# A change to a kernel

A Trainium2 kernel in raw Bass. Each change is traced through the code before it is run; then its result is given, and at the end why.

## The inputs

From the reference program:

~~~python
kernel_name = 'mk_prb_d1_jaxref_r8_3a9162'
~~~

The reference program's inputs, by name, type and shape:

~~~text
L0_attn_x: float32 [8, 512, 128]
L0_attn_norm_w: float32 [128]
L0_attn_in_proj_w: float32 [512, 128]
L0_attn_conv_w: float32 [256, 1, 4]
L0_attn_conv_b: float32 [256]
L0_attn_x_proj_w: float32 [40, 256]
L0_attn_dt_proj_w: float32 [256, 8]
L0_attn_dt_proj_b: float32 [256]
L0_attn_A_log: float32 [256, 16]
L0_attn_D_param: float32 [256]
L0_attn_out_proj_w: float32 [128, 256]
L0_ffn_w_router: float32 [8, 128]
L0_ffn_w_gate: float32 [8, 128, 352]
L0_ffn_w_up: float32 [8, 128, 352]
L0_ffn_w_down: float32 [8, 352, 128]
~~~

## The kernel

This version passes the check below. Parts that the changes do not touch are left out, as marked.

~~~python
import numpy as np
import concourse.bass as bass
from concourse import mybir
from contextlib import ExitStack
FP32 = mybir.dt.float32
BF16 = mybir.dt.bfloat16
ALU = mybir.AluOpType
ACT = mybir.ActivationFunctionType
AX = mybir.AxisListType
def build(nc, x, norm_w, w_in, conv_w, conv_b, x_proj, x_proj_r, dt_proj, dt_b, a_log, d_par, w_out,
          w_router, w_gate, w_up, w_down, ident, rank8, before, steps, pick, x_slots, y_slots, out):
    P = 128
    NB, T, H = 8, 512, 128
    TT = T // P
    NT = NB * TT
    NH = 2
    C = NH * P
    S = 16
    K = conv_w.shape[0]
    R = dt_proj.shape[0]
    E, F = w_gate.shape[0], w_gate.shape[2]
    FC = [(f, min(128, F - f)) for f in range(0, F, 128)]
    NJ = 72
    assert NJ * P >= 2 * NT * P + E * (P - 1) and x_slots.shape[0] == (NJ + 1) * P
    MB = NJ // (NB - 2)
    KB = 96
    ND = 4
    NG = 4
    LN_EPS = 1e-5
    RMS_EPS = float(np.finfo(np.float32).eps)
    ST_LN, ST_RMS, ST_NORM, ST_TOP, ST_SEL, ST_SLOT, ST_TILE = 7, 15, 20, 33, 34, 55, 59
    ctx = ExitStack()
    with ctx:
        def sb(name, shape, dt=FP32):
            return ctx.enter_context(nc.sbuf_tensor(name, shape, dt))
        def sem(name):
            return ctx.enter_context(nc.semaphore(name))
        id_sb = sb("id_sb", [P, P])
# ... lines 39 to 43 left out
        xp_sb = sb("xp_sb", [P, NH, R + 2 * S])
# ... lines 45 to 53 left out
        wu_sb = sb("wu_sb", [P, E, F])
        wd_sb = sb("wd_sb", [P, E, 3, H])
        x_sb = sb("x_sb", [P, NT, H])
        stat = sb("stat", [P, NT, 6])
        tmp = [sb(f"tmp{i}", [P, NT]) for i in range(4)]
        mean = sb("mean", [P, NT])
        rstd = sb("rstd", [P, NT])
        rms = sb("rms", [P, NT])
        xn_all = sb("xn_all", [P, NT, H])
        before_sb = sb("before_sb", [P, P])
        ones_sb = sb("ones_sb", [P, P])
        steps_sb = sb("steps_sb", [P, NT + NJ])
        zero_sb = sb("zero_sb", [P, NT])
        xhT = sb("xhT", [P, NB, T + K - 1])
# ... lines 68 to 77 left out
        tsum = sb("tsum", [1, NJ])
        texp = sb("texp", [1, NJ], mybir.dt.int32)
        acc = x_sb
        xs = [sb(f"xs{i}", [P, H]) for i in range(2)]
        xT = [sb(f"xT{i}", [P, P]) for i in range(2)]
        th = sb("th", [P, F])
        ga = sb("ga", [P, F])
        hid = sb("hid", [P, F])
        hidT = sb("hidT", [P, len(FC), P])
        ys = [sb(f"ys{i}", [P, H]) for i in range(2)]
        u_sb = [sb(f"u_sb{i}", [P, NH, T]) for i in range(2)]
        zs_sb = sb("zs_sb", [P, NH, T])
        delta = [sb(f"delta{i}", [P, NH, T]) for i in range(2)]
        du = [sb(f"du{i}", [P, NH, T]) for i in range(2)]
        b_row = [sb(f"b_row{i}", [KB, T], BF16) for i in range(2)]
        b_rem = sb("b_rem", [KB, T])
        b_mid = sb("b_mid", [KB, T], BF16)
        b_all = sb("b_all", [P, 2, T])
        pick_sb = sb("pick_sb", [KB, S])
        pick_bf = sb("pick_bf", [KB, S, P], BF16)
        xb_sb = sb("xb_sb", [P, NH, KB])
        bc_sb = [sb(f"bc_sb{i}", [P, TT, 2 * S]) for i in range(2)]
# ... lines 100 to 120 left out
        bank = [ctx.enter_context(nc.psum_tensor(f"bank{i}", [P, 512], FP32)) for i in range(8)]
        DBU = bank[0:2]
        HT = [bank[2 + q][:, :].rearrange("p (a c) -> p a c", a=2) for q in range(2)]
        YB = bank[2:4]
        FB = bank[4:6]
        GB, UB = bank[6], bank[7]
        XB = bank[1]
        XO = len(FC) * P
        TB = (bank[0:2], bank[6:8])
        names = """in_small in_taps in_x0 in_x1 in_x2 in_x3 in_moe fill w_scaled ones xn_c rk_mm scat xs_in0 xs_in1 xt_mm xt_rdy th_rdy ga_rdy hid_rdy hq_mm hq_rdy dn_mm ys_rdy ys_out0 ys_out1 gat0 gat1 gat2 gat3 comb dbuT_a sp_corr a_ready stats_bn st rms_rt xn_w xh_w xn_pe xnT_a xnT_c xh_pe xhT_c
                   lgmm lg_c rt exp_rt rt_p x_pad acc_w g_mm u_mm
                   bb_mm bb_cp dbu_p pick_rdy pick_dve br_mm br_hi br_rem br_mid br_rdy dbu_rdy da_rdy h_rdy ht_rdy y_acc
                   xc_mm u_rdy v_mm v_out bc_mm bc_rdy z_mm z_rdy sp_exp sp_ln
                   sp_rem sp_w z_th wdt_mm wdt_rdy delta_rdy du_rdy dut_mm dut_rdy yb_mm g_sum g_rdy o_mm o_rdy o_out pool_go""".split()
        s = {k: sem(k) for k in names}
        BEGIN = {"o_mm": 1, "hid_rdy": 1, "hq_rdy": 1, "dn_mm": 1, "u_mm": 1, "ga_rdy": 1, "hq_mm": 1, "ys_rdy": 1,
                 "ys_out0": 16, "ys_out1": 16, "xh_pe": 2, "xn_pe": 2, "xnT_a": 2, "xhT_c": 2, "lgmm": 2 * TT, "bb_cp": 2, "dbu_p": 4}
        def begin(eng, *mine):
            for name in mine:
                eng.sem_inc(s[name], BEGIN[name])
        def wait(eng, name, val):
            val = val + BEGIN.get(name, 0)
            if isinstance(val, int) and val <= 0:
                return
            eng.wait_ge(s[name], val)
        MOE = [k for k in range(S) if k % 4 != 3]
        assert len(MOE) == MB and MB % 2 == 0
        def tile_of(b, k):
            return (b - 1) * MB + sum(m < k for m in MOE)
        def par_of(k):
            return sum(m < k for m in MOE) % 2
        def half_of(b, k):
            return (b - 1) * (MB // 2) + sum(m < k for m in MOE) // 2
        MSTEPS = (NB - 2) * S
        Z_STEP = {8: 1, 9: 0}
        block = ctx.enter_context(nc.Block())
        x_v = x.rearrange("(n p) h -> p n h", p=P)
        out_v = out.rearrange("(n p) h -> p n h", p=P)
        SMALL = 16 * 16
        NX, XT = 4, NT // 4
        zblk = g_sb[:, 0, 0:P]
        @block.sync
        def _(sp):
# ... lines 164 to 166 left out
            sp.wait_ge(s["ones"], 3)
            sp.wait_ge(s["in_small"], SMALL)
            sp.wait_ge(s[f"in_x{NX - 1}"], 16)
            sp.dma_start(x_slots.rearrange("(p a) h -> p (a h)", p=P).rearrange("p (r c) -> p r c", c=P),
                         zblk[:, :].unsqueeze(1).to_broadcast([P, NJ + 1, P])).then_inc(s["fill"], 16)
            sp.dma_start(wg_sb[:, :, :], w_gate.rearrange("e h f -> h e f")).then_inc(s["in_moe"], 16)
            sp.dma_start(wu_sb[:, :, :], w_up.rearrange("e h f -> h e f")).then_inc(s["in_moe"], 16)
            for c, (f0, fn) in enumerate(FC):
                sp.dma_start(wd_sb[0:fn, :, c, :], w_down[:, f0:f0 + fn, :].rearrange("e f h -> f e h")).then_inc(s["in_moe"], 16)
            def load(j, q):
                wait(sp, "xt_mm", j - 1)
                sp.dma_start(xs[q][:, :], x_slots[bass.ds(j * P, P), :]).then_inc(s[f"xs_in{q}"], 16)
            def store(j, q):
                wait(sp, "ys_rdy", j + 1)
                sp.dma_start(y_slots[bass.ds(j * P, P), :], ys[q][:, :]).then_inc(s[f"ys_out{q}"], 16)
            sp.wait_ge(s["scat"], 16 * 2 * NT)
            load(0, 0)
            load(1, 1)
            with sp.Fori(1, NJ // 2) as i:
                load(2 * i, 0)
                store(2 * i - 2, 0)
                load(2 * i + 1, 1)
                store(2 * i - 1, 1)
            load(NJ, 0)
            store(NJ - 2, 0)
            store(NJ - 1, 1)
            for b in range(NB):
                if b < NB - 1:
                    sp.wait_ge(s["comb"], 2 * TT * (b + 1))
                else:
                    sp.wait_ge(s["o_rdy"], NB)
                sp.dma_start(out_v[:, b * TT:(b + 1) * TT, :], acc[:, b * TT:(b + 1) * TT, :]).then_inc(s["o_out"], 16)
            sp.wait_ge(s["o_out"], 16 * NB)
        def remainder(eng, ops, b):
            eng.wait_ge(s["sp_corr"], b + 1)
            ops.tensor_tensor(sp_m[:, :, :], sp_m[:, :, :], sp_y[:, :, :], ALU.subtract).then_inc(s["sp_rem"], 1)
        def softplus(eng, ops, b, q):
            eng.wait_ge(s["sp_rem"], b + 1)
            eng.wait_ge(s["sp_ln"], b + 1)
            wait(eng, "da_rdy", 2 * S * (b - 1))
            ops.tensor_tensor(delta[q][:, :, :], sp_l[:, :, :], sp_m[:, :, :], ALU.add).then_inc(s["delta_rdy"], 1)
        def input_scale(eng, ops, b, q):
            eng.wait_ge(s["delta_rdy"], b + 1)
            if not isinstance(b, int):
                eng.wait_ge(s["dut_mm"], 2)
            ops.tensor_tensor(du[q][:, :, :], delta[q][:, :, :], u_sb[q][:, :, :], ALU.mult).then_inc(s["du_rdy"], 1)
        @block.scalar
        def _(act):
# ... lines 215 to 227 left out
            def turned(b, q):
                bn, bh = TB[q]
                wait(act, "xn_pe", b + 1)
                wait(act, "lgmm", TT * (b - 1))
                nc.scalar.activation(xnT_st[q], bn[:, :], ACT.Copy).then_inc(s["xnT_a"], 1)
                wait(act, "xh_pe", b + 1)
                nc.scalar.activation(xhT[:, bass.ds(b, 1), K - 1:], bh[:, :], ACT.Copy).then_inc(s["xhT_c"], 1)
# ... lines 235 to 243 left out
            def decay(b, q, k, halves=(0, 1)):
                n = b * S + k
                for hf in halves:
                    wait(act, "h_rdy", 2 * (n - ND) + hf + 1)
                    if k == 0 and hf == 0:
                        act.wait_ge(s["delta_rdy"], b + 1)
                    nc.scalar.activation(da[k % ND][:, hf, :], delta[q][:, hf, :], ACT.Exp,
                                         scale=a_sb[:, hf, k:k + 1]).then_inc(s["da_rdy"], 1)
            def scaled(b, k):
                q = b % 2
                if b == 0:
                    wait(act, "dbu_rdy", 2 * (k - 1))
                    if k == 0:
                        act.wait_ge(s["dut_rdy"], 2)
                elif k < 4:
                    act.wait_ge(s["h_rdy"], 2 * (b * S + k - 1))
                    act.wait_ge(s["dut_rdy"], 4)
                else:
                    act.wait_ge(s["dbu_rdy"], 2 * (S + k - 3))
                for t in range(TT):
                    last = nc.scalar.activation(dbuT[k % 2][:, t, :], duT[:, t, :], ACT.Copy,
                                                scale=bc_sb[q][:, t, k:k + 1])
                last.then_inc(s["dbuT_a"], 1)
            def input_turned(i):
                for c in range(2):
                    act.wait_ge(s["dut_mm"], 2 * i + c + 1)
                    nc.scalar.activation(duT[:, 2 * c:2 * c + 2, :], FB[1 - c][:, :].rearrange("p (a c) -> p a c", a=2),
                                         ACT.Copy).then_inc(s["dut_rdy"], 1)
            def b_copy(b, k):
                m = (b - 1) * S + k
                act.wait_ge(s["bb_mm"], m + 1)
                wait(act, "dbu_p", 2 * (m - 1))
                nc.scalar.activation(b_all[:, k % 2, :], DBU[0][:, :], ACT.Copy).then_inc(s["bb_cp"], 1)
            def step(b, q, k, more, moe, edge):
                ahead = (b, q, k + 2) if k + 2 < S else (b + 1, 1 - q, k + 2 - S) if more else None
                if not edge:
                    b_copy(ahead[0], ahead[2])
                if moe and k in MOE:
                    slots_out(b, k)
                if ahead:
                    decay(*ahead)
                if edge and k == 0 and not more:
                    wait(act, "dbu_p", 2 * (MSTEPS + 2))
                    input_turned(1)
                if edge and k + 1 < S and (more or k > 0):
                    scaled(b, k + 1)
                if k in Z_STEP:
                    z_gate(b, k)
                if moe:
                    experts_out(b, k)
                if more:
                    front(b + 1, 1 - q, k)
            def z_gate(b, k):
                i, hf = k - 8, Z_STEP[k]
                if i == 0:
                    wait(act, "g_rdy", 2 * b)
                act.wait_ge(s["z_mm"], 2 * b + i + 1)
                nc.scalar.activation(zs_sb[:, hf, :], FB[hf][:, :], ACT.Tanh, scale=0.5).then_inc(s["z_th"], 1)
            def slots_out(b, k):
                j, q = tile_of(b, k) + 1, 1 - par_of(k)
                act.wait_ge(s["xt_mm"], j + 1)
                nc.scalar.activation(xT[q][:, :], XB[:, XO:XO + P], ACT.Copy).then_inc(s["xt_rdy"], 1)
            def experts_out(b, k):
                j, here, prev = tile_of(b, k), k in MOE, k - 1 in MOE
                if here:
                    act.wait_ge(s["g_mm"], j + 1)
                    wait(act, "ga_rdy", j)
                    nc.scalar.activation(th[:, :], GB[:, 0:F], ACT.Tanh, scale=0.5).then_inc(s["th_rdy"], 1)
                if prev:
                    wait(act, "hq_mm", j)
                    wait(act, "dn_mm", j - 1)
                    nc.scalar.activation(hidT[:, :, :].rearrange("p c t -> p (c t)"), XB[:, 0:len(FC) * P],
                                         ACT.Copy).then_inc(s["hq_rdy"], 1)
                    q = par_of(k - 1)
                    wait(act, "dn_mm", j)
                    wait(act, f"ys_out{q}", 16 * half_of(b, k - 1))
                    nc.scalar.activation(ys[q][:, :], XB[:, 0:H], ACT.Copy).then_inc(s["ys_rdy"], 1)
            def front(b, q, k):
                if k == 3:
                    wait(act, "g_sum", 2 * (b - 1))
                    wait(act, "du_rdy", b - 1)
                    for hf in range(NH):
                        act.wait_ge(s["xc_mm"], 2 * b + hf + 1)
                        nc.scalar.activation(u_sb[q][:, hf, :], FB[hf][:, :], ACT.Silu,
                                             bias=cb_sb[:, hf:hf + 1]).then_inc(s["u_rdy"], 1)
                if k in (5, 6):
                    hf = k - 5
                    if hf == 0:
                        wait(act, "delta_rdy", b)
                    act.wait_ge(s["v_mm"], 2 * b + hf + 1)
                    nc.scalar.activation(sp_m[:, hf, :], FB[hf][:, :], ACT.Relu, bias=dtb_sb[:, hf:hf + 1])
                    nc.scalar.activation(sp_y[:, hf, :], FB[hf][:, :], ACT.Abs,
                                         bias=dtb_sb[:, hf:hf + 1]).then_inc(s["v_out"], 1)
                    act.wait_ge(s["v_out"], 2 * b + hf + 1)
                    nc.scalar.activation(sp_y[:, hf, :], sp_y[:, hf, :], ACT.Exp, scale=-1.0).then_inc(s["sp_exp"], 1)
                if k == 7:
                    act.wait_ge(s["bc_mm"], b + 1)
                    nc.scalar.activation(bc_sb[q][:, :, :], FB[0][:, 0:TT * 2 * S].rearrange("p (t c) -> p t c", t=TT),
                                         ACT.Copy).then_inc(s["bc_rdy"], 1)
                    act.wait_ge(s["sp_w"], b + 1)
                    nc.scalar.activation(sp_l[:, :, :], sp_d[:, :, :], ACT.Ln).then_inc(s["sp_ln"], 1)
                if k == 11:
                    act.wait_ge(s["br_mm"], b)
                    nc.scalar.activation(b_row[q][:, :], FB[0][0:KB, :], ACT.Copy).then_inc(s["br_hi"], 1)
                if k == 13:
                    act.wait_ge(s["br_rem"], b)
                    nc.scalar.activation(b_row[q][32:64, :], b_rem[32:64, :], ACT.Copy)
                    nc.scalar.activation(b_mid[64:96, :], b_rem[64:96, :], ACT.Copy).then_inc(s["br_mid"], 1)
            for k in range(9):
                front(0, 0, k)
            input_turned(0)
            decay(0, 0, 0)
            decay(0, 0, 1)
            scaled(0, 0)
            for k in range(S):
                step(0, 0, k, True, False, True)
            act.wait_ge(s["xt_mm"], 1)
            nc.scalar.activation(xT[0][:, :], XB[:, XO:XO + P], ACT.Copy).then_inc(s["xt_rdy"], 1)
            b_copy(1, 0)
# ... lines 363 to 371 left out
        def _(pool):
            begin(pool, "dbu_p")
            with nc.allow_non_contiguous_dma(reason="taps over all partitions"):
                pool.dma_start(cw_sb[:, :, :].rearrange("p k c -> p (k c)"),
                               conv_w.rearrange("(a k) c -> a (k c)", a=1).to_broadcast([P, K * C])).then_inc(s["in_taps"], 16)
            nc.gpsimd.memset(xhT[:, :, 0:K - 1], 0.0).then_inc(s["x_pad"], 1)
            nc.gpsimd.memset(xb_sb[:, :, :], 0.0).then_inc(s["pick_rdy"], 1)
            nc.gpsimd.memset(ones_sb[:, :], 1.0).then_inc(s["ones"], 1)
            nc.gpsimd.memset(zero_sb[:, :], 0.0).then_inc(s["ones"], 1)
            nc.gpsimd.memset(zblk, 0.0).then_inc(s["ones"], 1)
            pool.wait_ge(s["in_small"], SMALL)
            pool.wait_ge(s["in_taps"], 16)
            pool.wait_ge(s["a_ready"], 1)
            nc.gpsimd.tensor_scalar(a_sb[:, :, :], a_sb[:, :, :], -1.0, 1.0, ALU.mult, ALU.mult).then_inc(s["w_scaled"], 1)
            nc.gpsimd.tensor_scalar(wz_sb[:, :], win_sb[:, C:2 * C], nw_sb[:, 0:1], 1.0, ALU.mult, ALU.mult).then_inc(s["w_scaled"], 1)
            nc.gpsimd.tensor_scalar(wo_sb[:, :, :], wo_sb[:, :, :], 0.5, 1.0, ALU.mult, ALU.mult).then_inc(s["w_scaled"], 1)
            nc.gpsimd.tensor_scalar(wk_sb[:, 0, :], win_sb[:, 0:C], nw_sb[:, 0:1], 1.0, ALU.mult, ALU.mult).then_inc(s["w_scaled"], 1)
            pool.wait_ge(s["w_scaled"], 4)
            for k in range(K - 1, -1, -1):
                nc.gpsimd.tensor_tensor(wk_sb[:, k, :], wk_sb[:, 0, :], cw_sb[:, k, :], ALU.mult).then_inc(s["w_scaled"], 1)
            pool.wait_ge(s["pick_rdy"], 1)
            for i in range(3):
                nc.gpsimd.tensor_copy(xb_sb[:, :, i * 32:i * 32 + S], xp_sb[:, :, R:R + S]).then_inc(s["pick_rdy"], 1)
            with pool.Fori(0, NB) as b:
                pool.wait_ge(s["xn_w"], b * TT + TT)
                nc.gpsimd.tensor_tensor(acc[:, bass.ds(b * TT, TT), :], x_sb[:, bass.ds(b * TT, TT), :],
                                        xn_all[:, bass.ds(b * TT, TT), :], ALU.add).then_inc(s["acc_w"], 1)
            def scaled(b, q, k):
                m, n = (b - 1) * S + k, b * S + k
                if k == 0:
                    pool.wait_ge(s["du_rdy"], b + 1)
                wait(pool, "bb_cp", m + 1)
                pool.wait_ge(s["h_rdy"], 2 * (n - 1))
                for hf in range(NH):
                    nc.gpsimd.tensor_tensor(dbu[k % 2][:, hf, :], du[q][:, hf, :], b_all[:, k % 2, :],
                                            ALU.mult).then_inc(s["dbu_p"], 1)
            def step(b, q, k, more, back, edge):
                if not edge:
                    if k + 1 < S:
                        scaled(b, q, k + 1)
                    else:
                        scaled(b + 1, 1 - q, 0)
                elif not more and k == 0:
                    scaled(b, q, 1)
                if back and k == 2:
                    gate(b - 1, 1 - q)
                if more:
                    front(b + 1, 1 - q, k)
            def gate(b, q):
                for hf in range(NH):
                    pool.wait_ge(s["g_sum"], 2 * b + hf + 1)
                    if hf == 0:
                        pool.wait_ge(s["z_rdy"], 2 * b + 2)
                    nc.gpsimd.tensor_tensor(g_sb[:, hf, :], g_sb[:, hf, :], zs_sb[:, hf, :], ALU.mult).then_inc(s["g_rdy"], 1)
            def front(b, q, k):
                if k == 9:
                    remainder(pool, nc.gpsimd, b)
                if k == 10:
                    softplus(pool, nc.gpsimd, b, q)
                if k == 11:
                    input_scale(pool, nc.gpsimd, b, q)
            def scatter(n0, n1):
                for n in range(n0, n1):
                    for c in range(2):
                        nc.gpsimd.indirect_dma_start(x_slots, bass.IndirectOffsetOnAxis(ap=slot[:, c, n:n + 1], axis=0),
                                                     xn_all[:, n, :], None).then_inc(s["scat"], 16)
            def gather(n):
                wait(pool, "comb", 2 * (n - NG + 1))
                for c in range(2):
                    nc.gpsimd.indirect_dma_start(yg[:, n % NG, c, :], None, y_slots,
                                                 bass.IndirectOffsetOnAxis(ap=slot[:, c, n:n + 1], axis=0)).then_inc(s[f"gat{n % NG}"], 16)
# ... lines 443 to 461 left out
        def _(dve):
            begin(dve, "hid_rdy", "ga_rdy")
            cnt = [0]
            def st(ins):
                cnt[0] += 1
                ins.then_inc(s["st"], 1)
                dve.wait_ge(s["st"], cnt[0])
# ... lines 469 to 475 left out
            def inverse_root(dst, roots):
                dve.wait_ge(s["rms_rt"], roots)
                st(nc.vector.reciprocal(dst[:, :], root[:, :]))
                st(nc.vector.tensor_tensor(a[:, :], dst[:, :], dst[:, :], ALU.mult))
                st(nc.vector.tensor_tensor(a[:, :], a[:, :], v1[:, :], ALU.mult))
                st(nc.vector.tensor_scalar(a[:, :], a[:, :], -0.5, 1.5, ALU.mult, ALU.add))
                st(nc.vector.tensor_tensor(dst[:, :], dst[:, :], a[:, :], ALU.mult))
# ... lines 483 to 511 left out
            nc.vector.tensor_copy(pick_bf[:, :, :], pick_sb[:, :].unsqueeze(2).to_broadcast([KB, S, P])).then_inc(s["pick_dve"], 1)
# ... lines 513 to 595 left out
            def skip(b, q):
                wait(dve, "o_mm", b)
                for hf in range(NH):
                    dve.wait_ge(s["yb_mm"], 2 * b + hf + 1)
                    nc.vector.scalar_tensor_tensor(g_sb[:, hf, :], u_sb[q][:, hf, :], d_sb[:, hf:hf + 1], YB[hf][:, :],
                                                   ALU.mult, ALU.add).then_inc(s["g_sum"], 1)
            def store(b):
                wait(dve, "o_mm", b + 1)
                a_b = acc[:, bass.ds(b * TT, TT), :]
                nc.vector.tensor_tensor(a_b, GB[:, :].rearrange("p (t c) -> p t c", t=TT), a_b,
                                        ALU.add).then_inc(s["o_rdy"], 1)
            def experts(b, k):
                j = tile_of(b, k)
                dve.wait_ge(s["th_rdy"], j + 1)
                wait(dve, "hid_rdy", j)
                nc.vector.scalar_tensor_tensor(ga[:, :], th[:, :], 1.0, GB[:, 0:F], ALU.add, ALU.mult).then_inc(s["ga_rdy"], 1)
                wait(dve, "ga_rdy", j + 1)
                wait(dve, "u_mm", j + 1)
                wait(dve, "hq_mm", j)
                nc.vector.tensor_tensor(hid[:, :], ga[:, :], UB[:, 0:F], ALU.mult).then_inc(s["hid_rdy"], 1)
            def combine(n):
                dve.wait_ge(s[f"gat{n % NG}"], 32 * (n // NG + 1))
                if n < NT - TT:
                    dve.wait_ge(s["o_rdy"], n // TT + 1)
                for c, p in enumerate((p1, p2)):
                    if c:
                        dve.wait_ge(s["comb"], 2 * n + 1)
                    nc.vector.scalar_tensor_tensor(acc[:, n, :], yg[:, n % NG, c, :], p[:, n:n + 1], acc[:, n, :],
                                                   ALU.mult, ALU.add).then_inc(s["comb"], 1)
            def soft(b):
                dve.wait_ge(s["sp_exp"], 2 * b + 2)
                nc.vector.tensor_scalar(sp_d[:, :, :], sp_y[:, :, :], 1.0, None, ALU.add).then_inc(s["sp_w"], 1)
                dve.wait_ge(s["sp_w"], b + 1)
                nc.vector.scalar_tensor_tensor(sp_y[:, :, :], sp_d[:, :, :], -1.0, sp_y[:, :, :], ALU.add,
                                               ALU.subtract).then_inc(s["sp_corr"], 1)
            def step(b, q, k, more, back, moe):
                scans(b, k)
                if back and k == 1:
                    skip(b - 1, 1 - q)
                if back and k == 4:
                    store(b - 1)
                if k > 0:
                    sums(b, q, k - 1)
                elif back:
                    sums(b - 1, 1 - q, S - 1)
                if moe and k in MOE:
                    experts(b, k)
                if more and k == 7:
                    soft(b + 1)
                if k in Z_STEP:
                    z_gate(b, k)
                if more and k in (12, 13):
                    b_rest(b + 1, 1 - q, k)
                if isinstance(b, int) and b == 0:
                    if k == 9:
                        remainder(dve, nc.vector, 1)
                    if k == 10:
                        softplus(dve, nc.vector, 1, 1)
                    if k == 11:
                        input_scale(dve, nc.vector, 1, 1)
                if not more and k > 0:
                    combine(2 * k - 2)
                    combine(2 * k - 1)
            def b_rest(b, q, k):
                if k == 12:
                    dve.wait_ge(s["br_hi"], b)
                    nc.vector.tensor_tensor(b_rem[:, :], FB[0][0:KB, :], b_row[q][:, :], ALU.subtract).then_inc(s["br_rem"], 1)
                else:
                    dve.wait_ge(s["br_mid"], b)
                    nc.vector.tensor_tensor(b_row[q][64:96, :], b_rem[64:96, :], b_mid[64:96, :],
                                            ALU.subtract).then_inc(s["br_rdy"], 1)
            def z_gate(b, k):
                i, hf = k - 8, Z_STEP[k]
                dve.wait_ge(s["z_th"], 2 * b + i + 1)
                nc.vector.scalar_tensor_tensor(zs_sb[:, hf, :], zs_sb[:, hf, :], 1.0, FB[hf][:, :], ALU.add,
                                               ALU.mult).then_inc(s["z_rdy"], 1)
            soft(0)
            remainder(dve, nc.vector, 0)
# ... lines 674 to 691 left out
        def _(pe):
            begin(pe, "o_mm", "dn_mm", "u_mm", "hq_mm", "xh_pe", "xn_pe", "lgmm")
            MM = nc.tensor.matmul
# ... lines 695 to 731 left out
            def b_spread(b, q, k):
                m = (b - 1) * S + k
                if k == 0:
                    pe.wait_ge(s["br_rdy"], b)
                wait(pe, "bb_cp", m)
                MM(DBU[0][:, :], pick_bf[:, k, :], b_row[q][:, :], start=True, stop=True).then_inc(s["bb_mm"], 1)
# ... lines 738 to 748 left out
            def h_turn(b, k, parts=(0, 1)):
                n = b * S + k
                pe.wait_ge(s["h_rdy"], 2 * n + 2)
                if k == 0:
                    wait(pe, "g_sum", 2 * b)
                for i in parts:
                    wait(pe, "y_acc", TT * (n - 1) + 2 * i + 2)
                    for t in (2 * i, 2 * i + 1):
                        for hf in range(NH):
                            last = nc.tensor.transpose(HT[i][:, t % 2, hf * P:(hf + 1) * P], h_sb[k % 2][:, hf, t * P:(t + 1) * P], id_sb[:, :])
                    last.then_inc(s["ht_rdy"], 1)
            TAPS = {0: ((0, 0), (0, 1), (0, 2)), 1: ((0, 3), (1, 0)), 2: ((1, 1), (1, 2), (1, 3))}
            def front(b, q, k):
                for hf, tap in TAPS.get(k, ()):
                    if hf == 0 and tap == 0 and (not isinstance(b, int) or b > 0):
                        if isinstance(b, int):
                            pe.wait_ge(s["dut_rdy"], 2)
                        else:
                            pe.wait_ge(s["br_rem"], b - 1)
                    last = MM(FB[hf][:, :], wk_sb[:, tap, hf * P:(hf + 1) * P], xhT[:, bass.ds(b, 1), tap:tap + T],
                              start=(tap == 0), stop=(tap == K - 1))
                    if tap == K - 1:
                        last.then_inc(s["xc_mm"], 1)
                if k in (4, 5):
                    hf = k - 4
                    if hf == 0:
                        pe.wait_ge(s["u_rdy"], 2 * b + 2)
                        pe.wait_ge(s["wdt_rdy"], 1)
                    for c in range(NH):
                        last = MM(FB[hf][:, :], wdt_sb[:, c, hf * P:(hf + 1) * P], u_sb[q][:, c, :], start=(c == 0), stop=(c == 1))
                    last.then_inc(s["v_mm"], 1)
                if k == 7:
                    pe.wait_ge(s["v_out"], 2 * b + 1)
                    for t in range(TT):
                        for hf in range(NH):
                            last = MM(FB[0][:, t * 2 * S:(t + 1) * 2 * S], u_sb[q][:, hf, t * P:(t + 1) * P], xp_sb[:, hf, R:],
                                      start=(hf == 0), stop=(hf == 1))
                    last.then_inc(s["bc_mm"], 1)
                if k == 10:
                    wait(pe, "z_rdy", 2 * b)
                    for hf in range(NH):
                        last = MM(FB[0][0:KB, :], xb_sb[:, hf, :], u_sb[q][:, hf, :], start=(hf == 0), stop=(hf == 1))
                    last.then_inc(s["br_mm"], 1)
            def z_mm(b, k, more):
                hf = Z_STEP[k + 1]
                if more:
                    if hf:
                        pe.wait_ge(s["v_out"], 2 * b + 4)
                    else:
                        pe.wait_ge(s["bc_rdy"], b + 2)
                else:
                    pe.wait_ge(s["dut_rdy"], 4)
                MM(FB[hf][:, :], wz_sb[:, hf * P:(hf + 1) * P], xhT[:, bass.ds(b, 1), K - 1:], start=True,
                   stop=True).then_inc(s["z_mm"], 1)
            def y_turn(b):
                pe.wait_ge(s["y_acc"], TT * S * (b + 1))
                for hf in range(NH):
                    for t in range(TT):
                        last = nc.tensor.transpose(YB[hf][:, t * P:(t + 1) * P], y_sb[:, t, hf * P:(hf + 1) * P], id_sb[:, :])
                    last.then_inc(s["yb_mm"], 1)
            def project(b):
                pe.wait_ge(s["g_rdy"], 2 * b + 2)
                for t in range(TT):
                    for hf in range(NH):
                        last = MM(GB[:, t * H:(t + 1) * H], g_sb[:, hf, t * P:(t + 1) * P], wo_sb[:, hf, :],
                                  start=(hf == 0), stop=(hf == 1))
                last.then_inc(s["o_mm"], 1)
            def hidden_turn(j):
                wait(pe, "hid_rdy", j)
                for c, (f0, fn) in enumerate(FC):
                    last = nc.tensor.transpose(XB[0:fn, c * P:(c + 1) * P], hid[:, f0:f0 + fn], id_sb[:, :])
                last.then_inc(s["hq_mm"], 1)
            def slots_turn(j, q, half):
                pe.wait_ge(s[f"xs_in{q}"], 16 * (half + 1))
                nc.tensor.transpose(XB[:, XO:XO + P], xs[q][:, :], id_sb[:, :]).then_inc(s["xt_mm"], 1)
            def expert(j):
                return nc.tensor.value_load(texp[0:1, bass.ds(j, 1)], min_val=0, max_val=E - 1)
            def down(j, e):
                wait(pe, "hq_rdy", j)
                for c, (f0, fn) in enumerate(FC):
                    last = MM(XB[:, 0:H], hidT[0:fn, c, :], wd_sb[0:fn, bass.ds(e, 1), c, :], start=(c == 0),
                              stop=(c == len(FC) - 1))
                last.then_inc(s["dn_mm"], 1)
            def gate(j, q, e):
                pe.wait_ge(s["xt_rdy"], j + 1)
                wait(pe, "ga_rdy", j)
                MM(GB[:, 0:F], xT[q][:, :], wg_sb[:, bass.ds(e, 1), :], start=True, stop=True).then_inc(s["g_mm"], 1)
            def up(j, q, e):
                wait(pe, "hid_rdy", j)
                MM(UB[:, 0:F], xT[q][:, :], wu_sb[:, bass.ds(e, 1), :], start=True, stop=True).then_inc(s["u_mm"], 1)
            def step(b, q, k, more, back, moe, edge, e_prev):
                here, prev = moe and k in MOE, moe and k - 1 in MOE
                j = tile_of(b, k)
                e_here = expert(j) if here else None
                h_at = (b, k - 1) if k > 0 else (b - 1, S - 1) if back else None
                if back and k == 1:
                    h_at = None
                if not edge:
                    b_spread(b if k + 2 < S else b + 1, q if k + 2 < S else 1 - q, (k + 2) % S)
                elif back and k == 0:
                    input_turn(b, q)
                elif k > 1 or not back:
                    dbu_turn(b, k)
                if back and k == 1:
                    y_turn(b - 1)
                if h_at:
                    h_turn(*h_at, (0,))
                if here:
                    wait(pe, "ys_rdy", j - 1 if prev else j)
                    pe.wait_ge(s["xt_rdy"], j + 1)
                    slots_turn(j + 1, 1 - par_of(k), half_of(b, k) + par_of(k))
                if h_at:
                    h_turn(*h_at, (1,))
                if here:
                    if k == 4:
                        pe.wait_ge(s["o_rdy"], b)
                    gate(j, par_of(k), e_here)
                if prev:
                    if here:
                        pe.wait_ge(s["xt_rdy"], j + 2)
                    else:
                        wait(pe, "ys_rdy", j - 1)
                    hidden_turn(j)
                if here:
                    up(j, par_of(k), e_here)
                if back and k == 1:
                    h_turn(b, 0)
                if prev and not here:
                    down(j, e_prev)
                if more and k != 4:
                    front(b + 1, 1 - q, k)
                if k + 1 in Z_STEP:
                    z_mm(b, k, more)
                if back and k == 3:
                    project(b - 1)
                if prev and here:
                    down(j, e_prev)
                if more and k == 4:
                    front(b + 1, 1 - q, k)
                return e_here
            def batch(b, q, more, back, moe, edge):
                e = None
                for k in range(S):
                    e = step(b, q, k, more, back, moe, edge, e)
            pe.wait_ge(s["w_scaled"], 8)
            wait(pe, "xhT_c", NB)
            pe.wait_ge(s["x_pad"], 1)
            for k in range(8):
                front(0, 0, k)
                if k == 5:
                    pe.wait_ge(s["st"], ST_SEL)
                    pe.wait_ge(s["ones"], 1)
                    sel_v = sel[:, :, :].rearrange("p n e -> p (n e)")
                    MM(bank[2][:, 0:NT * E], before_sb[:, :], sel_v, start=True, stop=True).then_inc(s["rk_mm"], 1)
                    MM(bank[2][:, NT * E:2 * NT * E], ones_sb[:, :], sel_v, start=True, stop=True).then_inc(s["rk_mm"], 1)
            input_turn(0, 0)
            pe.wait_ge(s["st"], ST_TILE)
# ... lines 906 to 919 left out
_IN = ["x", "norm_w", "w_in", "conv_w", "conv_b", "x_proj", "x_proj_r", "dt_proj", "dt_b", "a_log", "d_par", "w_out",
       "w_router", "w_gate", "w_up", "w_down", "ident", "rank8", "before", "steps", "pick"]
def kernel(L0_attn_x, L0_attn_norm_w, L0_attn_in_proj_w, L0_attn_conv_w, L0_attn_conv_b, L0_attn_x_proj_w,
# ... lines 923 to 926 left out
    def halves(a):
        a = np.asarray(a)
        return a.reshape(2, 128, -1).transpose(1, 0, 2)
    arrays = {
# ... lines 931 to 947 left out
        "rank8": np.tile(8.0 - np.arange(8, dtype=np.float32), (128, 1)),
        "before": np.triu(np.ones((128, 128), np.float32), 1),
        "steps": np.tile(np.concatenate([128 * np.arange(32), np.arange(72)]).astype(np.float32), (128, 1)),
    }
    arrays["pick"] = np.tile(np.eye(32, 16, dtype=np.float32), (3, 1))
    nc = bacc.Bacc("TRN2", target_bir_lowering=False, num_devices=1)
    sent, args = {}, []
    for name in _IN:
        a = np.ascontiguousarray(arrays[name])
        sent[f"in_{name}"] = a
        args.append(nc.dram_tensor(f"in_{name}", a.shape, mybir.dt.from_np(a.dtype), kind="ExternalInput").ap())
    out = nc.dram_tensor("out", (4096, 128), FP32, kind="ExternalOutput").ap()
    x_slots = nc.dram_tensor("x_slots", (73 * 128, 128), FP32, kind="Internal").ap()
    y_slots = nc.dram_tensor("y_slots", (72 * 128, 128), FP32, kind="Internal").ap()
# ... lines 962 to 965 left out
~~~

## The check

Each version is built for the chip and then run in the instruction-level simulator with its race detector on. The run must end, and the outputs must be finite and agree with the reference within bounds. A version can fail by a data race, a semaphore race, a deadlock, NaN or inf, wrong values, a read of memory that it has not written, or a refusal by the build. The simulator fills memory that was never written with NaN and refuses most reads of bytes that still belong to an earlier tile.

## Change 1, to the kernel above

~~~diff
--- before.py
+++ after.py
@@ -24,6 +24,7 @@
     assert NJ * P >= 2 * NT * P + E * (P - 1) and x_slots.shape[0] == (NJ + 1) * P
     MB = NJ // (NB - 2)
     KB = 96
+    NXS = 4
     ND = 4
     NG = 4
     LN_EPS = 1e-5
@@ -54,14 +55,11 @@
         wu_sb = sb("wu_sb", [P, E, F])
         wd_sb = sb("wd_sb", [P, E, 3, H])
         x_sb = sb("x_sb", [P, NT, H])
-        stat = sb("stat", [P, NT, 6])
         tmp = [sb(f"tmp{i}", [P, NT]) for i in range(4)]
         mean = sb("mean", [P, NT])
         rstd = sb("rstd", [P, NT])
         rms = sb("rms", [P, NT])
         xn_all = sb("xn_all", [P, NT, H])
-        before_sb = sb("before_sb", [P, P])
-        ones_sb = sb("ones_sb", [P, P])
         steps_sb = sb("steps_sb", [P, NT + NJ])
         zero_sb = sb("zero_sb", [P, NT])
         xhT = sb("xhT", [P, NB, T + K - 1])
@@ -78,7 +76,7 @@
         tsum = sb("tsum", [1, NJ])
         texp = sb("texp", [1, NJ], mybir.dt.int32)
         acc = x_sb
-        xs = [sb(f"xs{i}", [P, H]) for i in range(2)]
+        xs = [sb(f"xs{i}", [P, H]) for i in range(NXS)]
         xT = [sb(f"xT{i}", [P, P]) for i in range(2)]
         th = sb("th", [P, F])
         ga = sb("ga", [P, F])
@@ -90,6 +88,10 @@
         delta = [sb(f"delta{i}", [P, NH, T]) for i in range(2)]
         du = [sb(f"du{i}", [P, NH, T]) for i in range(2)]
         b_row = [sb(f"b_row{i}", [KB, T], BF16) for i in range(2)]
+        bct_full = sb("bct_full", [P, T])
+        bct = bct_full[0:2 * S, :]
+        before_sb, ones_sb = bct_full[:, 0:P], bct_full[:, P:2 * P]
+        stat = bct_full[:, 2 * P:2 * P + NT * 6].rearrange("p (n s) -> p n s", s=6)
         b_rem = sb("b_rem", [KB, T])
         b_mid = sb("b_mid", [KB, T], BF16)
         b_all = sb("b_all", [P, 2, T])
@@ -127,9 +129,9 @@
         XB = bank[1]
         XO = len(FC) * P
         TB = (bank[0:2], bank[6:8])
-        names = """in_small in_taps in_x0 in_x1 in_x2 in_x3 in_moe fill w_scaled ones xn_c rk_mm scat xs_in0 xs_in1 xt_mm xt_rdy th_rdy ga_rdy hid_rdy hq_mm hq_rdy dn_mm ys_rdy ys_out0 ys_out1 gat0 gat1 gat2 gat3 comb dbuT_a sp_corr a_ready stats_bn st rms_rt xn_w xh_w xn_pe xnT_a xnT_c xh_pe xhT_c
+        names = """in_small in_taps in_x0 in_x1 in_x2 in_x3 in_moe fill w_scaled ones xn_c rk_mm scat xs_in0 xs_in1 xs_in2 xs_in3 xt_mm xt_rdy th_rdy ga_rdy hid_rdy hq_mm hq_rdy dn_mm ys_rdy ys_out0 ys_out1 gat0 gat1 gat2 gat3 comb dbuT_a sp_corr a_ready stats_bn st rms_rt xn_w xh_w xn_pe xnT_a xnT_c xh_pe xhT_c
                    lgmm lg_c rt exp_rt rt_p x_pad acc_w g_mm u_mm
-                   bb_mm bb_cp dbu_p pick_rdy pick_dve br_mm br_hi br_rem br_mid br_rdy dbu_rdy da_rdy h_rdy ht_rdy y_acc
+                   bct_rdy bb_mm bb_cp dbu_p pick_rdy pick_dve br_mm br_hi br_rem br_mid br_rdy dbu_rdy da_rdy h_rdy ht_rdy y_acc
                    xc_mm u_rdy v_mm v_out bc_mm bc_rdy z_mm z_rdy sp_exp sp_ln
                    sp_rem sp_w z_th wdt_mm wdt_rdy delta_rdy du_rdy dut_mm dut_rdy yb_mm g_sum g_rdy o_mm o_rdy o_out pool_go""".split()
         s = {k: sem(k) for k in names}
@@ -144,7 +146,7 @@
                 return
             eng.wait_ge(s[name], val)
         MOE = [k for k in range(S) if k % 4 != 3]
-        assert len(MOE) == MB and MB % 2 == 0
+        assert len(MOE) == MB and MB % NXS == 0
         def tile_of(b, k):
             return (b - 1) * MB + sum(m < k for m in MOE)
         def par_of(k):
@@ -152,7 +154,7 @@
         def half_of(b, k):
             return (b - 1) * (MB // 2) + sum(m < k for m in MOE) // 2
         MSTEPS = (NB - 2) * S
-        Z_STEP = {8: 1, 9: 0}
+        Z_STEP = {8: 1, 11: 0}
         block = ctx.enter_context(nc.Block())
         x_v = x.rearrange("(n p) h -> p n h", p=P)
         out_v = out.rearrange("(n p) h -> p n h", p=P)
@@ -173,23 +175,22 @@
             sp.dma_start(wu_sb[:, :, :], w_up.rearrange("e h f -> h e f")).then_inc(s["in_moe"], 16)
             for c, (f0, fn) in enumerate(FC):
                 sp.dma_start(wd_sb[0:fn, :, c, :], w_down[:, f0:f0 + fn, :].rearrange("e f h -> f e h")).then_inc(s["in_moe"], 16)
-            def load(j, q):
-                wait(sp, "xt_mm", j - 1)
-                sp.dma_start(xs[q][:, :], x_slots[bass.ds(j * P, P), :]).then_inc(s[f"xs_in{q}"], 16)
+            def load(j, i):
+                wait(sp, "xt_mm", j - NXS + 1)
+                sp.dma_start(xs[i][:, :], x_slots[bass.ds(j * P, P), :]).then_inc(s[f"xs_in{i}"], 16)
             def store(j, q):
                 wait(sp, "ys_rdy", j + 1)
                 sp.dma_start(y_slots[bass.ds(j * P, P), :], ys[q][:, :]).then_inc(s[f"ys_out{q}"], 16)
             sp.wait_ge(s["scat"], 16 * 2 * NT)
-            load(0, 0)
-            load(1, 1)
-            with sp.Fori(1, NJ // 2) as i:
-                load(2 * i, 0)
-                store(2 * i - 2, 0)
-                load(2 * i + 1, 1)
-                store(2 * i - 1, 1)
+            for i in range(NXS):
+                load(i, i)
+            with sp.Fori(1, NJ // NXS) as n:
+                for i in range(NXS):
+                    load(NXS * n + i, i)
+                    store(NXS * (n - 1) + i, i % 2)
             load(NJ, 0)
-            store(NJ - 2, 0)
-            store(NJ - 1, 1)
+            for i in range(NXS):
+                store(NJ - NXS + i, i % 2)
             for b in range(NB):
                 if b < NB - 1:
                     sp.wait_ge(s["comb"], 2 * TT * (b + 1))
@@ -276,9 +277,12 @@
                 nc.scalar.activation(b_all[:, k % 2, :], DBU[0][:, :], ACT.Copy).then_inc(s["bb_cp"], 1)
             def step(b, q, k, more, moe, edge):
                 ahead = (b, q, k + 2) if k + 2 < S else (b + 1, 1 - q, k + 2 - S) if more else None
+                here, prev = moe and k in MOE, moe and k - 1 in MOE
+                if prev and not here:
+                    hidden_out(b, k)
                 if not edge:
                     b_copy(ahead[0], ahead[2])
-                if moe and k in MOE:
+                if here:
                     slots_out(b, k)
                 if ahead:
                     decay(*ahead)
@@ -287,14 +291,18 @@
                     input_turned(1)
                 if edge and k + 1 < S and (more or k > 0):
                     scaled(b, k + 1)
+                if here:
+                    gate_out(b, k)
+                    if prev:
+                        hidden_out(b, k)
                 if k in Z_STEP:
                     z_gate(b, k)
-                if moe:
-                    experts_out(b, k)
+                if prev:
+                    out_out(b, k)
                 if more:
                     front(b + 1, 1 - q, k)
             def z_gate(b, k):
-                i, hf = k - 8, Z_STEP[k]
+                i, hf = int(k > 8), Z_STEP[k]
                 if i == 0:
                     wait(act, "g_rdy", 2 * b)
                 act.wait_ge(s["z_mm"], 2 * b + i + 1)
@@ -303,21 +311,22 @@
                 j, q = tile_of(b, k) + 1, 1 - par_of(k)
                 act.wait_ge(s["xt_mm"], j + 1)
                 nc.scalar.activation(xT[q][:, :], XB[:, XO:XO + P], ACT.Copy).then_inc(s["xt_rdy"], 1)
-            def experts_out(b, k):
-                j, here, prev = tile_of(b, k), k in MOE, k - 1 in MOE
-                if here:
-                    act.wait_ge(s["g_mm"], j + 1)
-                    wait(act, "ga_rdy", j)
-                    nc.scalar.activation(th[:, :], GB[:, 0:F], ACT.Tanh, scale=0.5).then_inc(s["th_rdy"], 1)
-                if prev:
-                    wait(act, "hq_mm", j)
-                    wait(act, "dn_mm", j - 1)
-                    nc.scalar.activation(hidT[:, :, :].rearrange("p c t -> p (c t)"), XB[:, 0:len(FC) * P],
-                                         ACT.Copy).then_inc(s["hq_rdy"], 1)
-                    q = par_of(k - 1)
-                    wait(act, "dn_mm", j)
-                    wait(act, f"ys_out{q}", 16 * half_of(b, k - 1))
-                    nc.scalar.activation(ys[q][:, :], XB[:, 0:H], ACT.Copy).then_inc(s["ys_rdy"], 1)
+            def gate_out(b, k):
+                j = tile_of(b, k)
+                act.wait_ge(s["g_mm"], j + 1)
+                wait(act, "ga_rdy", j)
+                nc.scalar.activation(th[:, :], GB[:, 0:F], ACT.Tanh, scale=0.5).then_inc(s["th_rdy"], 1)
+            def hidden_out(b, k):
+                j = tile_of(b, k)
+                wait(act, "hq_mm", j)
+                wait(act, "dn_mm", j - 1)
+                nc.scalar.activation(hidT[:, :, :].rearrange("p c t -> p (c t)"), XB[:, 0:len(FC) * P],
+                                     ACT.Copy).then_inc(s["hq_rdy"], 1)
+            def out_out(b, k):
+                j, q = tile_of(b, k), par_of(k - 1)
+                wait(act, "dn_mm", j)
+                wait(act, f"ys_out{q}", 16 * half_of(b, k - 1))
+                nc.scalar.activation(ys[q][:, :], XB[:, 0:H], ACT.Copy).then_inc(s["ys_rdy"], 1)
             def front(b, q, k):
                 if k == 3:
                     wait(act, "g_sum", 2 * (b - 1))
@@ -337,19 +346,21 @@
                     act.wait_ge(s["v_out"], 2 * b + hf + 1)
                     nc.scalar.activation(sp_y[:, hf, :], sp_y[:, hf, :], ACT.Exp, scale=-1.0).then_inc(s["sp_exp"], 1)
                 if k == 7:
-                    act.wait_ge(s["bc_mm"], b + 1)
-                    nc.scalar.activation(bc_sb[q][:, :, :], FB[0][:, 0:TT * 2 * S].rearrange("p (t c) -> p t c", t=TT),
-                                         ACT.Copy).then_inc(s["bc_rdy"], 1)
+                    act.wait_ge(s["br_mm"], b + 1)
+                    nc.scalar.activation(bct, FB[0][0:2 * S, :], ACT.Copy).then_inc(s["bct_rdy"], 1)
+                    if not isinstance(b, int) or b > 0:
+                        nc.scalar.activation(b_row[q][:, :], FB[0][0:KB, :], ACT.Copy).then_inc(s["br_hi"], 1)
                     act.wait_ge(s["sp_w"], b + 1)
                     nc.scalar.activation(sp_l[:, :, :], sp_d[:, :, :], ACT.Ln).then_inc(s["sp_ln"], 1)
-                if k == 11:
-                    act.wait_ge(s["br_mm"], b)
-                    nc.scalar.activation(b_row[q][:, :], FB[0][0:KB, :], ACT.Copy).then_inc(s["br_hi"], 1)
-                if k == 13:
-                    act.wait_ge(s["br_rem"], b)
-                    nc.scalar.activation(b_row[q][32:64, :], b_rem[32:64, :], ACT.Copy)
-                    nc.scalar.activation(b_mid[64:96, :], b_rem[64:96, :], ACT.Copy).then_inc(s["br_mid"], 1)
-            for k in range(9):
+                if k == 9:
+                    act.wait_ge(s["bc_mm"], b + 1)
+                    nc.scalar.activation(bc_sb[q][:, :, :], FB[0][:, :].rearrange("p (t c) -> p t c", t=TT)[:, :, 0:2 * S],
+                                         ACT.Copy).then_inc(s["bc_rdy"], 1)
+                    if not isinstance(b, int) or b > 0:
+                        act.wait_ge(s["br_rem"], b)
+                        nc.scalar.activation(b_row[q][32:64, :], b_rem[32:64, :], ACT.Copy)
+                        nc.scalar.activation(b_mid[64:96, :], b_rem[64:96, :], ACT.Copy).then_inc(s["br_mid"], 1)
+            for k in range(10):
                 front(0, 0, k)
             input_turned(0)
             decay(0, 0, 0)
@@ -376,6 +387,7 @@
                                conv_w.rearrange("(a k) c -> a (k c)", a=1).to_broadcast([P, K * C])).then_inc(s["in_taps"], 16)
             nc.gpsimd.memset(xhT[:, :, 0:K - 1], 0.0).then_inc(s["x_pad"], 1)
             nc.gpsimd.memset(xb_sb[:, :, :], 0.0).then_inc(s["pick_rdy"], 1)
+            nc.gpsimd.memset(bct_full[:, 2 * P + NT * 6:], 0.0).then_inc(s["x_pad"], 1)
             nc.gpsimd.memset(ones_sb[:, :], 1.0).then_inc(s["ones"], 1)
             nc.gpsimd.memset(zero_sb[:, :], 0.0).then_inc(s["ones"], 1)
             nc.gpsimd.memset(zblk, 0.0).then_inc(s["ones"], 1)
@@ -391,7 +403,8 @@
                 nc.gpsimd.tensor_tensor(wk_sb[:, k, :], wk_sb[:, 0, :], cw_sb[:, k, :], ALU.mult).then_inc(s["w_scaled"], 1)
             pool.wait_ge(s["pick_rdy"], 1)
             for i in range(3):
-                nc.gpsimd.tensor_copy(xb_sb[:, :, i * 32:i * 32 + S], xp_sb[:, :, R:R + S]).then_inc(s["pick_rdy"], 1)
+                n = S if i else 2 * S
+                nc.gpsimd.tensor_copy(xb_sb[:, :, i * 32:i * 32 + n], xp_sb[:, :, R:R + n]).then_inc(s["pick_rdy"], 1)
             with pool.Fori(0, NB) as b:
                 pool.wait_ge(s["xn_w"], b * TT + TT)
                 nc.gpsimd.tensor_tensor(acc[:, bass.ds(b * TT, TT), :], x_sb[:, bass.ds(b * TT, TT), :],
@@ -644,7 +657,7 @@
                     soft(b + 1)
                 if k in Z_STEP:
                     z_gate(b, k)
-                if more and k in (12, 13):
+                if more and k in (8, 10):
                     b_rest(b + 1, 1 - q, k)
                 if isinstance(b, int) and b == 0:
                     if k == 9:
@@ -657,7 +670,7 @@
                     combine(2 * k - 2)
                     combine(2 * k - 1)
             def b_rest(b, q, k):
-                if k == 12:
+                if k == 8:
                     dve.wait_ge(s["br_hi"], b)
                     nc.vector.tensor_tensor(b_rem[:, :], FB[0][0:KB, :], b_row[q][:, :], ALU.subtract).then_inc(s["br_rem"], 1)
                 else:
@@ -665,7 +678,7 @@
                     nc.vector.tensor_tensor(b_row[q][64:96, :], b_rem[64:96, :], b_mid[64:96, :],
                                             ALU.subtract).then_inc(s["br_rdy"], 1)
             def z_gate(b, k):
-                i, hf = k - 8, Z_STEP[k]
+                i, hf = int(k > 8), Z_STEP[k]
                 dve.wait_ge(s["z_th"], 2 * b + i + 1)
                 nc.vector.scalar_tensor_tensor(zs_sb[:, hf, :], zs_sb[:, hf, :], 1.0, FB[hf][:, :], ALU.add,
                                                ALU.mult).then_inc(s["z_rdy"], 1)
@@ -764,7 +777,7 @@
                         if isinstance(b, int):
                             pe.wait_ge(s["dut_rdy"], 2)
                         else:
-                            pe.wait_ge(s["br_rem"], b - 1)
+                            pe.wait_ge(s["z_rdy"], 2 * (b - 1))
                     last = MM(FB[hf][:, :], wk_sb[:, tap, hf * P:(hf + 1) * P], xhT[:, bass.ds(b, 1), tap:tap + T],
                               start=(tap == 0), stop=(tap == K - 1))
                     if tap == K - 1:
@@ -779,16 +792,16 @@
                     last.then_inc(s["v_mm"], 1)
                 if k == 7:
                     pe.wait_ge(s["v_out"], 2 * b + 1)
-                    for t in range(TT):
-                        for hf in range(NH):
-                            last = MM(FB[0][:, t * 2 * S:(t + 1) * 2 * S], u_sb[q][:, hf, t * P:(t + 1) * P], xp_sb[:, hf, R:],
-                                      start=(hf == 0), stop=(hf == 1))
-                    last.then_inc(s["bc_mm"], 1)
-                if k == 10:
-                    wait(pe, "z_rdy", 2 * b)
                     for hf in range(NH):
                         last = MM(FB[0][0:KB, :], xb_sb[:, hf, :], u_sb[q][:, hf, :], start=(hf == 0), stop=(hf == 1))
                     last.then_inc(s["br_mm"], 1)
+                if k == 9:
+                    pe.wait_ge(s["bct_rdy"], b + 1)
+                    if not isinstance(b, int) or b > 0:
+                        pe.wait_ge(s["br_rem"], b)
+                    for t in range(TT):
+                        last = nc.tensor.transpose(FB[0][:, t * P:(t + 1) * P], bct_full[:, t * P:(t + 1) * P], id_sb[:, :])
+                    last.then_inc(s["bc_mm"], 1)
             def z_mm(b, k, more):
                 hf = Z_STEP[k + 1]
                 if more:
@@ -818,9 +831,9 @@
                 for c, (f0, fn) in enumerate(FC):
                     last = nc.tensor.transpose(XB[0:fn, c * P:(c + 1) * P], hid[:, f0:f0 + fn], id_sb[:, :])
                 last.then_inc(s["hq_mm"], 1)
-            def slots_turn(j, q, half):
-                pe.wait_ge(s[f"xs_in{q}"], 16 * (half + 1))
-                nc.tensor.transpose(XB[:, XO:XO + P], xs[q][:, :], id_sb[:, :]).then_inc(s["xt_mm"], 1)
+            def slots_turn(j, i, rounds):
+                pe.wait_ge(s[f"xs_in{i}"], 16 * (rounds + 1))
+                nc.tensor.transpose(XB[:, XO:XO + P], xs[i][:, :], id_sb[:, :]).then_inc(s["xt_mm"], 1)
             def expert(j):
                 return nc.tensor.value_load(texp[0:1, bass.ds(j, 1)], min_val=0, max_val=E - 1)
             def down(j, e):
@@ -856,7 +869,8 @@
                 if here:
                     wait(pe, "ys_rdy", j - 1 if prev else j)
                     pe.wait_ge(s["xt_rdy"], j + 1)
-                    slots_turn(j + 1, 1 - par_of(k), half_of(b, k) + par_of(k))
+                    i_next = sum(m < k for m in MOE) + 1
+                    slots_turn(j + 1, i_next % NXS, (b - 1) * (MB // NXS) + i_next // NXS)
                 if h_at:
                     h_turn(*h_at, (1,))
                 if here:
@@ -892,8 +906,9 @@
                     e = step(b, q, k, more, back, moe, edge, e)
             pe.wait_ge(s["w_scaled"], 8)
             wait(pe, "xhT_c", NB)
-            pe.wait_ge(s["x_pad"], 1)
-            for k in range(8):
+            pe.wait_ge(s["x_pad"], 2)
+            pe.wait_ge(s["pick_rdy"], 4)
+            for k in range(10):
                 front(0, 0, k)
                 if k == 5:
                     pe.wait_ge(s["st"], ST_SEL)
~~~

### Trace

1. The hunks in order:
- Adds `NXS = 4`.
- Drops the tensors `stat`, `before_sb` and `ones_sb`.
- `xs` grows from 2 to 4 buffers.
- Adds `bct_full` [128,512], with `bct` on rows 0:32. `before_sb` is columns 0:128, `ones_sb` 128:256 and `stat` 256:448.
- Adds semaphores `xs_in2`, `xs_in3` and `bct_rdy`.
- The assert becomes `MB % NXS`. `Z_STEP` moves half 0 from step 9 to 11.
- SP: a ring of four for loads, with the stores still alternating between `ys[0]` and `ys[1]`.
- ACT: `experts_out` is split into `gate_out`, `hidden_out` and `out_out`, and reordered. `front` copies `bct` and `b_row` at 7, and `bc_sb` and the remainders at 9.
- Pool: a memset of columns 448:512, and `xb_sb` columns 0:32.
- DVE: `b_rest` moves to 8 and 10.
- PE: the tap wait becomes `z_rdy`. The `br` matmul is at 7 and transposes at 9. `slots_turn` gets new indices, and the prologue waits change.

2. Ring of loads. `load(j, i)` waits `xt_mm >= j - 3`, which is the turn of tile j-4, the previous reader of `xs[j % 4]`. Loads 0 to 3 have non-positive values and do not wait. For n=1, load 4 waits 1 and load 7 waits 4. For n=17, load 71 waits 68. `load(72, 0)` waits 69. Readers: at b=1, k=0, `i_next`=1 gives buffer 1, round 0. At k=4 (three MOE steps below), `i_next`=4 gives buffer 0, round 1, which is tile 4. At b=6, k=14, `i_next`=12 gives buffer 0, round 5*3+3=18, so the wait is 16*19. Buffer 0 receives 1+17+1=19 loads. Each buffer has its own semaphore, as the DMA page of the Trainium skill requires for transfers in flight.

3. Can SP stall in a cycle? Storing tile j needs `ys_rdy`, whose `down` follows at most the `slots_turn` of tile j+2. Before `store(4n-4)`, loads run to 4n, at least two further than needed. Load 4n+i needs only the turn of 4n+i-4. Stores stay in tile order, so `ys_out{q}` counts still fit `half_of`. No cycle forms.

4. Aliased bytes. Does the `bct` write overrun `before_sb`, `ones_sb` or `stat` while still needed? ACT writes after `act.wait_ge(s["br_mm"], b + 1)`. PE issues the two rank matmuls at k==5, after `ST_SEL`=34, then `br` at 7. The tensor page says matmuls complete in program order, so `before_sb` and `ones_sb` have been read by then. The stat work ends under `ST_LN`=7, below 34. Part of that routine is left out, but the `st` chain orders it. Any other reader of those names would lie in omitted lines.

5. The transposes read all 128 rows: `bct_full[:, t * P:(t + 1) * P]`. Are rows 32:128 written? Columns 0:256 hold `before_sb` and `ones_sb`, already read by PE. Columns 256:448 are the 32*6 statistics, finite. Columns 448:512 come from the Pool memset, covered by `pe.wait_ge(s["x_pad"], 2)`. Rows 0:32 come from ACT under `bct_rdy`. Each output block has time on partitions and channel on columns, and the copy keeps `[:, :, 0:2 * S]`, so B and C land where the old layout had them. The other columns are unused.

6. `xb_sb` now carries C in columns 16:32, so `b_row` rows 16:32 hold C instead of zeros. Does that alter B's spread? `pick` is `np.eye(32, 16)` tiled three times, so rows 16:32 are zero and finite C times zero adds nothing. PE waits `pick_rdy` 4 = 1+3 before the first `br`.

7. FB[0] for batch b, produced during b-1:
- `v` at 4 is read by ACT at 5. `br` at 7 waits `v_out` 2b+1.
- ACT copies `bct` and `b_row`. DVE subtracts at 8 after `br_hi` b.
- Transposes at 9 wait `bct_rdy` b+1 and `br_rem` b. For b=0 there is no DVE reader.
- ACT copies at 9 after `bc_mm`. `z_mm` at k=10 waits `bc_rdy`, (b-1)+2 = b+1.
- ACT tanh and DVE gate run at 11. Next taps wait `z_rdy` 2(b-1), both halves of every batch through b-2.
DVE and ACT never share the bank unordered.

8. The final `input_turn(7)` also writes FB[0], and `br_rdy` now fires at step 10, before the step-11 gate. Is that read uncovered? In step (6,15) PE ran `h_turn(6,14)`, waiting `h_rdy` from scans issued on DVE after that gate. DVE is strict FIFO, so the gate has finished. In the prologue, `input_turn(0)` must respect the `bc_sb` copy; its waits are left out, and `bc_rdy` is still the semaphore of that read.

9. Row buffers. `b_row[q]` is written at step 7; its last old spread was copied by ACT at step (b-2,13), after `bb_mm`. `b_rem` is rewritten after `br_mid` of the previous batch was waited on by DVE. `b_mid` is rewritten after `br_rem` b, which follows the earlier `br_rdy` on DVE. Counts hold: `br_hi`, `br_rem`, `br_mid` and `br_rdy` skip batch 0, `br_mm` and `bct_rdy` do not. `bct` is rewritten after ACT itself waited for the previous `bc_mm`.

10. The ACT reorder at steps 3, 7, 11 and 15: `hidden_out` now precedes `b_copy`. PE must first pass `b_spread` of k+2, needing the copy for k+1, made by ACT at k-1. `h_turn(k-1)` needs scans fed by decays already issued. `hidden_turn` needs `hid_rdy`, from `th_rdy` of the previous step. All of it is behind ACT's position. `wait(pe, "ys_rdy", j - 1)` is met by the prior step's `out_out`.

11. Middle steps, such as k=9. ACT: `slots_out`, `decay`, `gate_out`, `hidden_out`, `out_out`, `front`. PE: slots turn, gate, hidden turn, up, front(9), down. PE's front(9) needs ACT step 7 and DVE step 8 only, so `dn_mm` comes before ACT's `bc_mm` wait matters. At 10, `z_mm` needs ACT step 9. DVE's step-10 `b_rest` needs `br_mid` from ACT step 9. The z counters use `int(k > 8)`, giving 0 then 1.

12. Prologue. Both PE and ACT run to 9. ACT 7 gets `br_mm` 1, then waits `sp_w`, as before. PE 9 needs only `bct_rdy`. `input_turned(0)` follows the ACT 9 copy. Space grows by 3072-1792 = 1280 bytes per partition, which is small. The new operands are SBUF to PSUM transposes, ACT PSUM reads and Pool SBUF writes, all allowed.

13. Weighing: no printed line gives a fault. The riskiest access is the full-height read of `bct_full`, closed by `x_pad` 2, `ST_SEL` and `bct_rdy`. Next is the reuse of FB[0] after the later z gate, closed by `z_rdy` and `h_rdy`. The remaining doubt lies in omitted readers and in `input_turn`. A pass is expected.

Verdict before the run: it passes the check (chance of passing: 86 in 100).

### Result

The version passed the check.

## Why change 1 passed

A near version failed with a data race:

~~~text
RaceCondition: Single-core race (core 0)
READ(xb_sb) without proper synchronization with prior op WRITE(xb_sb) which is Pool instruction #21, but this READ is only synchronized with Pool instructions through #20.
Prior Instruction I-1777 :  PL TensorCopy wait:S[pick_rdy]>=1 out=[dt.float32@xb_sb_set:[[192, 128], [96, 2], [1, 32]]] in=[dt.float32@xp_sb_set+8:[[80, 128], [40, 2], [1, 32]]]  update:S[pick_rdy]++1
[cut]
~~~

From that version to this one:

~~~diff
--- before.py
+++ after.py
@@ -908,4 +908,5 @@
             wait(pe, "xhT_c", NB)
             pe.wait_ge(s["x_pad"], 2)
+            pe.wait_ge(s["pick_rdy"], 4)
             for k in range(10):
                 front(0, 0, k)
~~~

The easiest place to break is the first `br` matmul. It used to run at k == 10 of a step, well after the prologue. Now `front(0, 0, 7)` issues it in the PE prologue, reading all of `xb_sb` as stationary operand. Pool writes that buffer in four instructions: the memset and three `tensor_copy`, each adding 1 to `pick_rdy`, so 4 means complete.

The prologue wait `pe.wait_ge(s["w_scaled"], 8)` does not cover them. Its eight increments (four scalings, then K = 4 tap products) come before the copies in Pool's order. `x_pad` 2 is earlier still.

The near version lacks only `pe.wait_ge(s["pick_rdy"], 4)`. Its message names the writer as Pool #21, a copy of inner size 32 that waits `pick_rdy` >= 1. That is the `i = 0` copy, since only it has `n = 2 * S`. The read is synchronized only through #20, likely the last tap product. The reader's id is cut, but the first `br` matmul is the likely one.

The deciding rule comes from the message and the code: the wait must cover the last writer, and earlier Pool increments do not reach it. The SBUF page gives PE its own read ports, so nothing there would order the pair. The near version on a chip: not run. In the kernel before the change, the wait that covered the step-10 `br` is not printed.

The trace in hindsight. The forecast was right. Step 6 decided it: "PE waits `pick_rdy` 4 = 1+3 before the first `br`", the line the near version lacks. Step 13 ranked the full-height `bct_full` read as riskiest and did not name the `xb_sb` read.

Recounted: load 71 waits 68, buffer 0 receives 1+17+1 = 19 loads and the last turn waits 16*19, columns 448:512 come from 256+192, space is 3072-1792 = 1280.

Step 4 rested on left-out statistics code and step 8 on the left-out `input_turn`. The pass settles both doubts for the simulator only.

To carry over. When a change moves the first read of a set-up buffer into the prologue, count the increments of that buffer's own semaphore through its last writer, and check that the reader waits for that count before the new first read; a wait on earlier instructions of the same writing engine does not cover it.
